# A change to a kernel

A Trainium2 kernel in raw Bass. Each change is traced through the code before it is run; then its result is given, and at the end why.

## The inputs

From the reference program:

~~~python
kernel_name = 'mk_seq_preln_d1_jaxref_r4_b1bb38'
~~~

The reference program's inputs, by name, type and shape:

~~~text
L0_attn_q_x: float32 [4, 2048, 256]
L0_attn_ln1_w: float32 [256]
L0_attn_ln1_b: float32 [256]
L0_attn_wq: float32 [256, 256]
L0_attn_bq: float32 [256]
L0_attn_wk: float32 [256, 256]
L0_attn_bk: float32 [256]
L0_attn_wv: float32 [256, 256]
L0_attn_bv: float32 [256]
L0_attn_wo: float32 [256, 256]
L0_attn_bo: float32 [256]
L0_attn_ln2_w: float32 [256]
L0_attn_ln2_b: float32 [256]
L0_attn_fc_w: float32 [256, 1024]
L0_attn_fc_b: float32 [1024]
L0_attn_proj_w: float32 [1024, 256]
L0_attn_proj_b: float32 [256]
L0_ffn_gate_w: float32 [8, 256]
L0_ffn_gate_b: float32 [8]
L0_ffn_expert_w: float32 [8, 256, 256]
L0_ffn_expert_b: float32 [8, 256]
~~~

## The kernel

This version passes the check below. Parts that the changes do not touch are left out, as marked.

~~~python
import numpy as np
from contextlib import ExitStack
import concourse.bass as bass
from concourse import mybir
BATCH, SEQ, D = 4, 2048, 256
H, HD = 16, 16
MLP = 4 * D
E = 8
TOP = 2
P = 128
NC = D // P
NM = MLP // P
T = 512
SUB = T // P
TILES = BATCH * SEQ // T
PER_BATCH = SEQ // T
RING = 4
XRING = 4
X2RING = 1
SLOTS = 4
NQ = 4
QT = T // NQ
HALF = QT // 2
TB = 2
TA = 2 * TB
BLOCK = TA * H
KG = HALF // (2 * TA)
ROUNDS = 4
TERMS = ((0, 0), (1, 0), (0, 1))
EPS = 1e-5
DEN_EPS = 1e-6
LAG = {"L": 0, "DS": 0, "D1": 0, "X": 0, "DV": 0, "DQ": 0, "DK": 0, "K0": 1, "K1": 1, "VL": 1, "VT": 1, "B0": 1, "Y": 2, "N": 2, "A2": 2, "R": 2, "YB": 2, "SA": 2, "N0": 2,
       "H": 2, "J7": 3, "JA": 3, "XS": 4, "J2": 4, "Z": 4, "E": 4, "F1": 7, "F3": 7, "F4": 7, "FX": 7, "XL": 7, "F2": 7}
FULL = ["L", "XS", "VL", "K0", "M1", "J2", "Y", "M2", "K1", "DS", "M3", "Z", "D1", "N0", "M4", "XL", "X", "J7", "JA", "YB", "E", "VT", "N", "DV", "A2",
        "DQ", "R", "DK", "F1", "H", "F3", "F4", "SA", "B0", "FX", "F2"]
HEAD = ["L", "XS", "VL", "K0", "M1", "J2", "Y", "M2", "K1", "DS", "M3", "Z", "D1", "N0", "M4", "XL", "E", "X", "J7", "JA", "YB", "G", "VT", "N", "DV", "A2",
        "DQ", "R", "DK", "F1", "H", "F3", "F4", "SA", "B0", "FX", "F2"]
def of_round(r):
    return "BC" if r[0] == "M" else r[0], int(r[1]) - 1
def rounds(name):
    out = {}
    for r in range(ROUNDS):
        c, b = {
            "pw_full0": (1, 0), "pw_free0": (1, 0), "pw_full1": (1, 0), "pw_free1": (1, 0), "rest_ready": (2, 0),
            "sa_full0": (0, r % 2 == 0), "sa_free0": (0, r % 2 == 0), "sa_full1": (0, r % 2 == 0), "sa_free1": (0, r % 2 == 0),
            "sc_full": (0, r == 1), "sc_free": (0, r == 1),
            "nd_out": (0, 16 * (r % 2)), "num_in0": (0, 48 * (r == 1)), "num_in1": (0, 48 * (r == ROUNDS - 1)),
        }[name]
        out.update({f"B{r + 1}": int(b), f"C{r + 1}": int(c), f"M{r + 1}": int(b) + int(c)})
    return out
INC = {
    "sa_full0": {"X": 1, "DV": 1, "DK": 1, **rounds("sa_full0")}, "sa_free0": {"X": 1, "DV": 1, "DK": 1, **rounds("sa_free0")},
    "sa_full1": {"X": 1, "DV": 1, "DK": 1, **rounds("sa_full1")}, "sa_free1": {"X": 1, "DV": 1, "DK": 1, **rounds("sa_free1")},
    "sb_full0": {"E": 1, "A2": 1, "F1": 1}, "sb_free0": {"E": 1, "A2": 1, "F1": 1}, "sb_full1": {"E": 1, "A2": 1, "F1": 1}, "sb_free1": {"E": 1, "A2": 1, "F1": 1},
    "pw_full0": {"W1": 1, "WS": 1, "VT": 1, "DQ": 1, "H": 1, "G": 1, **rounds("pw_full0")},
    "pw_free0": {"W1": 1, "WS": 1, "VT": 1, "DQ": 1, "H": 1, "G": 1, **rounds("pw_free0")},
    "pw_full1": {"VT": 1, "DQ": 1, "H": 1, **rounds("pw_full1")},
    "pw_free1": {"VT": 1, "DQ": 1, "H": 1, **rounds("pw_free1")},
    "sc_full": {"B0": 1, **rounds("sc_full")}, "sc_free": {"B0": 1, **rounds("sc_free")},
    "pj_full0": {"J7": 1, "F3": 1, "F2": 1}, "pj_free0": {"JA": 1, "F3": 1, "F2": 1},
    "pj_full1": {"J7": 1, "F3": 1, "F2": 1}, "pj_free1": {"JA": 1, "F3": 1, "F2": 1},
    "x_in": {"L": 16},
    "x2_out": {"XS": 16}, "x2_in": {"XL": 16},
    "var_ready": {"DS": 1, "A2": 1}, "rstd_ready": {"DS": 1, "A2": 1},
# ... lines 65 to 79 left out
    "x_sum": {"P": 1, "FX": 2 * E},
    "choice_ready": {"G": 1}, "chosen_in": {"P": 16, "G": 64},
    "pool_chain": {"YB": 1},
}
PARTS = {"DQ": (0, NC), "DK": (NC, 2 * NC), "DV": (2 * NC, 3 * NC)}
class Place:
    def __init__(self, stage, i, base, rates):
        self.stage, self.i, self.base, self.rates = stage, i, base, rates
        self.t = i - LAG[stage] if stage in LAG else None
    def at(self, name, more=0):
        value = self.base.get(name, 0) + more
        for index, rate in self.rates:
            if rate.get(name, 0):
                value = index * rate[name] + value
        return value
def total(stages):
    out = {}
    for name, by in INC.items():
        out[name] = sum(by.get(s, 0) for s in stages)
    return out
def plus(a, b, times=1):
    return {k: a.get(k, 0) + times * b.get(k, 0) for k in INC}
def walk(eng, run):
    base = total(["P"])
    def stages(names, i, rates):
        nonlocal base
        for s in names:
            run(Place(s, i, base, rates))
            base = plus(base, total([s]))
    def loop(lo, hi, names):
        nonlocal base
        rate = total(names)
        at = base
        with eng.Fori(0, hi - lo) as k:
            stages(names, k + lo, [(k, rate)])
        base = plus(at, rate, hi - lo)
    first = ["L", "DS", "D1", "X", "DV", "DQ", "DK"]
    second = ["K0", "K1", "VL", "VT", "B0"]
    late = ["XS", "J2", "Z", "E"]
    last = ["XL", "F1", "F3", "F4", "FX", "F2"]
    def without(names, *out):
        return [s for s in names if s not in out]
    stages(["DS"], 0, [])
    stages(["L"], 1, [])
    stages(["D1", "W1", "X", "DV", "DQ", "DK"], 0, [])
    stages(["DS", "D1", "VL", "K0", "K1", "X", "DV", "DQ", "DK", "WS", "VT", "B0"], 1, [])
    stages([s.replace("M", "B") for s in without(FULL, "J7", "JA", *late, *last)], 2, [])
    stages(without(FULL, *late, *last), 3, [])
    loop(4, 7, without(FULL, *last))
    at, rate, head = base, total(FULL), total(HEAD)
    epoch = plus(head, rate, PER_BATCH - 1)
    with eng.Fori(0, 2) as e:
        stages(HEAD, e * PER_BATCH + 7, [(e, epoch)])
        with eng.Fori(0, PER_BATCH - 1) as k:
            stages(FULL, e * PER_BATCH + k + 8, [(e, epoch), (k, rate)])
    base = plus(at, epoch, 2)
    stages(HEAD, 15, [])
    stages(without(FULL, *first), 16, [])
    stages(without(FULL, *first, *second), 17, [])
    stages(["XS", "C1", "J2", "C2", "Z", "C3", "C4", "XL", "J7", "JA", "E", "F1", "F3", "F4", "FX", "F2"], 18, [])
    stages(["XS", "J2", "Z", "XL", "E", "G", "F1", "F3", "F4", "FX", "F2"], 19, [])
    loop(20, 23, last)
def build(nc, x, wqkv, wo, fcw, pjw, gw, ew, eb, cols, rows, ident_d, mask_d, out):
    f32 = mybir.dt.float32
    f32r = mybir.dt.float32r
    ALU = mybir.AluOpType
    ACT = mybir.ActivationFunctionType
    AX = mybir.AxisListType.X
    ctx = ExitStack()
    with ctx:
        def sb(name, shape, dt=f32):
            return ctx.enter_context(nc.sbuf_tensor(name, shape, dt))
        def sem(name):
            return ctx.enter_context(nc.semaphore(name))
# ... lines 154 to 160 left out
        NCOL = 4 * NC + 3 * NC + NM
# ... lines 162 to 197 left out
        fqk = sb("fqk", [P, 2 * NC, T])
        kq = sb("kq", [P, 2, 2, H * HALF])
        kd, qd = kq[:, 0], kq[:, 1]
        vb = sb("vb", [P, 2 * NQ * KG, 2 * HD])
        vd = sb("vd", [P, H * HALF])
        am = sb("am", [P, NQ, 512])
        expb, relub = am[:, 0:2], am[:, 2:4]
        nd = sb("nd", [P, NC + 2, T])
        ot = sb("ot", [P, H, QT])
        w_x = nd[:, NC + 1].rearrange("p (c d) -> p c d", c=NC)
        num, den = nd[:, 0:NC], nd[:, NC]
        x1 = sb("x1", [P, SUB, D])
        pb128 = sb("pb128", [P, NC, P])
# ... lines 211 to 219 left out
        choice_i = ctx.enter_context(nc.sbuf_tensor("choice_i", [P, 4], mybir.dt.int32))
        ps = ctx.enter_context(nc.psum_tensor("ps", [P, NQ, 512], f32))
        sa, sb2 = [ps[:, n] for n in range(2)], [ps[:, 2 + n] for n in range(2)]
        pw = [ctx.enter_context(nc.psum_tensor(f"pw{n}", [P, 512], f32))[:, :] for n in range(2)]
        pj = [ctx.enter_context(nc.psum_tensor(f"pj{n}", [P, 512], f32)) for n in range(2)]
        qk_dram = [nc.dram_tensor(f"scratch_{n}", (2, 4 * NQ, D, HALF // 2), f32, kind="Internal").ap() for n in "qk"]
        x2_dram = nc.dram_tensor("scratch_x2", (TILES, P, SUB, D), f32, kind="Internal").ap()
        v_dram = nc.dram_tensor("scratch_v", (D, T), f32, kind="Internal").ap()
        nd_dram = nc.dram_tensor("scratch_nd", (NQ, 2 * HD, H, QT), f32, kind="Internal").ap()
        S = {name: sem(name) for name in INC}
# ... lines 230 to 232 left out
        x0_in = sem("x0_in")
        split_done = sem("split_done")
        x_t = x.rearrange("(n s p) d -> n p s d", s=SUB, p=P)
        out_t = out.rearrange("(n s p) d -> n p s d", s=SUB, p=P)
        block = ctx.enter_context(nc.Block())
        held = sem("held")
        def waiter(eng, own=False):
            def wait(name, value):
                if not isinstance(value, int) or value > 0:
                    eng.wait_ge(S[name], value)
                    if own and not isinstance(value, int):
                        eng.sem_inc(held, 1)
            return wait
        def qk_bank(j):
            return (pw[j], f"pw_full{j}") if j < NC else (sa[j % NC], f"sa_full{j % NC}")
        def more_chosen(eng):
            return eng.value_load(choice_i[0:1, TOP:TOP + 1], min_val=0, max_val=1)
        @block.sync
        def _(sp):
            wait = waiter(sp, own=True)
            sp.dma_start(x_sb[:, 0], x_t[0]).then_inc(x0_in, 16)
            for n, (dst, src) in enumerate([
                (ident[:, :], ident_d), (col[:, :], cols), (w_qkv[:, :, :, :], wqkv), (row[:, :], rows),
                (mask[:, :], mask_d), (w_fc32, fcw), (w_o32, wo), (w_pj32, pjw),
                (w_g[:, :, :], gw),
            ]):
                sp.dma_start(dst, src).then_inc(w_in[n], 16)
            def run(p):
                at = p.at
# ... lines 262 to 269 left out
                if p.stage == "XL":
                    wait("x2_out", at("x2_out"))
                    wait("out_stored", at("out_stored"))
                    sp.dma_start(out_sb[:, :, :], x2_dram[p.t]).then_inc(S["x2_in"], 16)
                if p.stage in ("DQ", "DK"):
                    for n, c in ((0, "q"),) if p.stage == "DQ" else ((1, "k"),):
                        for m in range(NC):
                            wait("f_ready", at("f_ready", m + 1))
                            sp.dma_start(qk_dram[n][p.t % 2].rearrange("u (c p) t -> c p u t", p=P)[m],
                                         fqk[:, NC * n + m].rearrange("p (u t) -> p u t", t=HALF // 2)
                                         ).then_inc(S[f"{c}_out"], 16)
                if p.stage == "VL":
                    wait("v_out", at("v_out"))
                    for u in range(2):
                        wait(f"pw_full{u}", at(f"pw_full{u}"))
                    if isinstance(p.t, int) and p.t == 0:
                        sp.wait_ge(const_done, 4)
                    src = v_dram.rearrange("(h d) (j b v t) -> j b v d h t", d=HD, j=NQ, b=2, v=2)
                    for j in range(NQ):
                        for b in range(2):
                            for v in range(2):
                                sp.dma_start(vd[2 * j + b::2 * NQ].rearrange("p (v h t) -> p v h t", v=2, h=H)[:, v],
# ... lines 292 to 312 left out
                if p.stage == "FX":
                    wait("choice_ready", at("choice_ready"))
                    more = more_chosen(sp)
                    with sp.If(more > 0):
                        with sp.Fori(0, E) as e:
                            sp.wait_ge(S["x_sum"], at("x_sum", 2 * e))
                            sp.sem_inc(held, 1)
                            sp.dma_start(w_x, ew[:, e]).then_inc(S["xw_in"], 16)
                            sp.dma_start(b_e[:, TOP], eb[:, e]).then_inc(S["xw_in"], 16)
                    with sp.Else():
                        sp.sem_inc(S["xw_in"], 32 * E)
                if p.stage == "F2":
                    for u in range(2):
                        wait(f"pj_free{u}", at(f"pj_free{u}", 1))
                    sp.dma_start(out_t[p.t], out_sb[:, :, :]).then_inc(S["out_stored"], 16)
            walk(sp, run)
            sp.wait_ge(S["out_stored"], 16 * (TILES + 1))
        @block.gpsimd
        def _(pool):
            wait = waiter(pool)
            nc.gpsimd.memset(mhalf[:, :], -0.5).then_inc(const_done, 1)
            nc.gpsimd.memset(vd[:, :], 0.0).then_inc(const_done, 1)
            nc.gpsimd.memset(vb[:, :, :], 1.0).then_inc(const_done, 1)
            nc.gpsimd.memset(held_act[:, :], 0.0).then_inc(const_done, 1)
            nc.gpsimd.memset(zero[:, :], 0.0).then_inc(const_done, 1)
            for j in range(NQ):
                nc.gpsimd.memset(den_eps[32 * j:32 * (j + 1)], DEN_EPS).then_inc(const_done, 1)
                pool.wait_ge(const_done, 6 + 2 * j)
                nc.gpsimd.memset(den_eps[32 * j:32 * j + HD], 0.0).then_inc(const_done, 1)
            pool.wait_ge(const_done, 5 + 2 * NQ)
            pool.wait_ge(w_in[3], 16)
            pool.sem_inc(S["s_ready"], 1)
            pool.sem_inc(S["acc_ready"], 1)
            pool.sem_inc(S["out_stored"], 16)
            for name in ("x_mm", "x_ge", "x_sum"):
                pool.sem_inc(S[name], 1)
            pool.sem_inc(S["xw_in"], 16)
            pool.sem_inc(S["chosen_in"], 16)
            def rows_of(lo):
                return row[:, lo:lo + D].unsqueeze(1).broadcast_to([P, SUB, D])
            def run(p):
                at = p.at
                if p.stage == "DS":
                    wait("var_ready", at("var_ready", 1))
                    nc.gpsimd.tensor_tensor(rs1[:, p.t % RING], var2[:, :, :],
                                            mhalf[:, :].rearrange("p (a s) -> p a s", a=2), ALU.pow).then_inc(S["rstd_ready"], 1)
                if p.stage == "YB":
                    wait("y_ready", at("y_ready"))
                    for u in range(2):
                        wait(f"pj_free{u}", at(f"pj_free{u}"))
                    nc.gpsimd.tensor_tensor(x1[:, :, :], x1[:, :, :], rows_of(0), ALU.add).then_inc(S["yb_ready"], 1)
                    slot = x_sb[:, p.t % XRING]
                    nc.gpsimd.tensor_tensor(slot, slot, rows_of(D), ALU.add).then_inc(S["pool_chain"], 1)
                if p.stage == "A2":
                    wait("var_ready", at("var_ready", 1))
                    nc.gpsimd.tensor_tensor(rs[:, :], var2[:, 0], mhalf[:, 0:SUB], ALU.pow).then_inc(S["rstd_ready"], 1)
                if p.stage == "SA":
                    slot = x_sb[:, p.t % XRING]
                    wait("h_ready", at("h_ready"))
                    wait("acc_ready", at("acc_ready"))
                    wait("pool_chain", at("pool_chain"))
                    pool.sem_inc(held, 1)
                    nc.gpsimd.tensor_tensor(slot, slot, x1[:, :, :], ALU.add).then_inc(S["s_ready"], 1)
                if p.stage == "J2":
                    wait("varz_ready", at("varz_ready", 1))
                    nc.gpsimd.tensor_tensor(rsz[:, :], varz[:, :], mhalf[:, 0:SUB], ALU.pow).then_inc(S["rstdz_ready"], 1)
            walk(pool, run)
        @block.scalar
        def _(act):
            wait = waiter(act)
            act.wait_ge(fold_done, 1)
            act.wait_ge(const_done, 5 + 2 * NQ)
            def run(p):
                at = p.at
                if p.stage == "X":
                    wait("rest_ready", at("rest_ready"))
                    wait("acc_ready", at("acc_ready"))
                    for c in range(NC):
                        wait(f"sa_full{c}", at(f"sa_full{c}", 1))
# ... lines 392 to 446 left out
                if p.stage == "G":
# ... lines 448 to 453 left out
                    for n in range(TOP):
                        e = act.value_load(choice_i[0:1, n:n + 1], min_val=0, max_val=E - 1)
                        act.dma_start(w_e[:, n], ew[:, e]).then_inc(S["chosen_in"], 16)
                        act.dma_start(b_e[:, n], eb[:, e]).then_inc(S["chosen_in"], 16)
                if p.stage in ("F1", "F3"):
                    if p.stage == "F3":
                        nc.scalar.activation(held_act[:, 1:2], held_act[:, 0:1], ACT.Gelu)
                    e = 0 if p.stage == "F1" else 1
                    if e == 0:
                        wait("v_out", at("v_out"))
                    wait("chosen_in", at("chosen_in"))
                    wait("acc_ready", at("acc_ready", -NC * e))
                    for m in range(NC):
                        name, bank = (("sb", sb2[m]), ("pj", pj[m][:, :]))[e]
                        wait(f"{name}_full{m}", at(f"{name}_full{m}", 1))
                        nc.scalar.activation((ge, ge3)[e][:, m], bank, ACT.Gelu,
                                             bias=b_e[:, e, m:m + 1]).then_inc(S[f"{name}_free{m}"], 1)
                if p.stage == "FX":
                    more = more_chosen(act)
                    with act.If(more > 0):
                        wait("acc_ready", at("acc_ready"))
                        wait("v_out", at("v_out"))
                        with act.Fori(0, E) as e:
                            for m in range(NC):
                                act.wait_ge(S["x_mm"], at("x_mm", 2 * e + m + 1))
                                nc.scalar.activation(ge[:, m], pj[m][:, :], ACT.Gelu,
                                                     bias=b_e[:, TOP, m:m + 1]).then_inc(S["x_ge"], 1)
                    with act.Else():
                        act.sem_inc(S["x_ge"], 2 * E)
            walk(act, run)
        @block.vector
        def _(dve):
            wait = waiter(dve)
            def run(p):
                at = p.at
                links = [0]
                def link(ins):
                    links[0] += 1
                    ins.then_inc(S["dve_chain"], 1)
                    wait("dve_chain", at("dve_chain", links[0]))
                def transposed(*banks):
                    for name in banks:
                        wait(name, at(name))
                def hold():
                    nc.vector.memset(held_at[:, :], 0.0)
                def stats(src, into):
                    hold()
                    for s in range(SUB):
                        last = nc.vector.bn_stats(stat[:, s], src[:, s])
                    link(last)
                    hold()
                    for s in range(SUB):
                        last = nc.vector.bn_aggr(into[:, s], stat[:, s])
                    link(last)
                def normed(dst, src, mean, rstd):
                    for s in range(SUB):
                        last = nc.vector.tensor_scalar(dst[:, s], src[:, s], mean(s), rstd(s), ALU.subtract, ALU.mult)
                    return last
                if p.stage in ("DS", "D1", "Y"):
                    slot = p.t % XRING
                    m1 = mv1[:, p.t % RING]
                    r1 = rs1[:, p.t % RING]
                if p.stage == "DS":
                    if isinstance(p.t, int) and p.t == 0:
                        dve.wait_ge(x0_in, 16)
                    wait("x_in", at("x_in"))
                    stats(x_sb[:, slot], mv)
                    nc.vector.tensor_copy(m1, mv[:, :, :])
                    nc.vector.tensor_scalar(var2[:, 0], mv[:, :, 1], 1.0 + EPS, EPS * EPS, ALU.mult, ALU.add)
                    nc.vector.tensor_scalar(var2[:, 1], mv[:, :, 1], EPS, None, ALU.add).then_inc(S["var_ready"], 1)
                if p.stage == "D1":
                    wait("rstd_ready", at("rstd_ready"))
                    transposed("sa_full0", "sa_full1")
                    normed(xhat, x_sb[:, slot], lambda s: m1[:, s, 0:1], lambda s: r1[:, 0, s:s + 1]).then_inc(S["xhat_ready"], 1)
                if p.stage == "W1":
                    dve.wait_ge(w_in[1], 16)
                    dve.wait_ge(const_done, 4)
                    wait("pw_full0", at("pw_full0", 1))
                    nc.vector.tensor_tensor(b_qkv, b_qkv, pw[0][:, 0:3 * NC], ALU.add).then_inc(S["pw_free0"], 1)
# ... lines 533 to 538 left out
                    nc.vector.tensor_tensor(b_fc, b_fc, pw[0][:, 0:NM], ALU.add).then_inc(S["pw_free0"], 1)
# ... lines 540 to 551 left out
                if p.stage in ("DQ", "DK"):
                    c = p.stage[1].lower()
                    wait(f"{c}_out", at(f"{c}_out"))
                    for j in range(*PARTS[p.stage]):
# ... lines 556 to 558 left out
                        nc.vector.scalar_tensor_tensor(fqk[:, j], expb[:, j % 2], 1.0, relub[:, j % 2],
                                                       ALU.min, ALU.add).then_inc(S["f_ready"], 1)
                def masked():
                    wait("sc_full", at("sc_full", 1))
                    for j in range(NQ):
                        last = nc.vector.tensor_tensor(am[:, j].rearrange("p (k n) -> p k n", n=BLOCK),
                                                       ps[:, j].rearrange("p (k n) -> p k n", n=BLOCK),
                                                       mask[:, 0:BLOCK].unsqueeze(1).broadcast_to([P, KG, BLOCK]), ALU.mult)
                    last.then_inc(S["sc_free"], 1)
                if p.stage == "B0":
                    wait("f_ready", at("f_ready"))
                    masked()
                elif p.stage[0] in "BCM":
                    parts, r = of_round(p.stage)
                    for u in range(2):
                        if "C" in parts:
                            m = 2 * r + u
                            wait(f"pw_free{u}", at(f"pw_free{u}", 1))
                            nc.vector.tensor_tensor(hidden[:, m % SLOTS, 1], gelub[:, u], hidden[:, m % SLOTS, 0].bitcast(f32),
                                                    ALU.subtract).then_inc(S["rest_ready"], 1)
# ... lines 579 to 585 left out
                def divided(half):
                    def part(tile):
                        return tile.rearrange("p c (j b t) -> p c j b t", j=NQ, b=2)[:, :, :, half]
                    d = part(nd[:, NC:NC + 1])[:, 0]
                    wait(f"num_in{half}", at(f"num_in{half}"))
                    link(nc.vector.reciprocal(d, d))
                    for c in range(NC):
                        n = part(num)[:, c]
                        last = nc.vector.tensor_tensor(n, n, d, ALU.mult)
                    link(last)
# ... lines 596 to 618 left out
                if p.stage == "JA":
# ... lines 620 to 623 left out
                    for u in range(2):
                        wait(f"pj_full{u}", at(f"pj_full{u}"))
                        nc.vector.tensor_tensor(x2[:, 2 * u:2 * u + 2], pj[u][:, :].rearrange("p (s d) -> p s d", d=D),
                                                x_sb[:, p.t % XRING, 2 * u:2 * u + 2], ALU.add).then_inc(S[f"pj_free{u}"], 1)
                if p.stage == "J2":
                    x2 = x2_sb[:, p.t % X2RING]
                    for u in range(2):
                        wait(f"pj_free{u}", at(f"pj_free{u}"))
                    stats(x2, mvz)
                    nc.vector.tensor_scalar(varz[:, :], mvz[:, :, 1], EPS, None, ALU.add).then_inc(S["varz_ready"], 1)
                if p.stage == "Z":
                    x2 = x2_sb[:, p.t % X2RING]
                    wait("rstdz_ready", at("rstdz_ready"))
                    transposed("pw_full0", "pw_full1")
                    normed(z, x2, lambda s: mvz[:, s, 0:1], lambda s: rsz[:, s:s + 1]).then_inc(S["z_ready"], 1)
                if p.stage == "G":
                    for c in range(NC):
                        wait(f"sb_free{c}", at(f"sb_free{c}"))
                    link(nc.vector.reduce_sum(gs[:, 0:NC], pooled[:, :, :], AX))
                    for c in range(NC):
                        last = nc.vector.tensor_copy(pb128[:, c], gs[:, c:c + 1].broadcast_to([P, P]))
                    last.then_inc(S["pool_ready"], 1)
                    wait("pw_full0", at("pw_full0", 1))
                    link(nc.vector.scalar_tensor_tensor(g8[:, LOGIT], pw[0][:, 0:E], 1.0 / SEQ, row[:, 2 * D:2 * D + E],
                                                        ALU.mult, ALU.add))
                    nc.vector.memset(held_at[:, :], 0.0).then_inc(S["pw_free0"], 1)
                    link(nc.vector.max(g8[:, TOP8], g8[:, LOGIT]))
                    nc.vector.tensor_scalar(g8[:, SHIFTED], g8[:, LOGIT], g8[:, TOP8, 0:1], None,
# ... lines 652 to 670 left out
                        last = nc.vector.scalar_tensor_tensor(g8[:, ONE + n], g8[:, RANK], g8[:, RANK8, n:n + 1],
                                                              g8[:, GATE], ALU.is_equal, ALU.mult)
                    link(last)
                    nc.vector.reduce_sum(gtop[:, :], g8[:, ONE:ONE + TOP], AX).then_inc(S["gate_ready"], 1)
                if p.stage == "F1":
                    wait("gate_ready", at("gate_ready"))
                    for m in range(NC):
                        wait(f"sb_free{m}", at(f"sb_free{m}", 1))
                        nc.vector.tensor_scalar(acc[:, m], ge[:, m], gtop[:, 0:1], None, ALU.mult).then_inc(S["acc_ready"], 1)
                if p.stage == "F4":
                    for m in range(NC):
                        wait(f"pj_free{m}", at(f"pj_free{m}"))
                        wait("acc_ready", at("acc_ready", m))
                        nc.vector.scalar_tensor_tensor(acc[:, m], ge3[:, m], gtop[:, 1:2], acc[:, m],
                                                       ALU.mult, ALU.add).then_inc(S["acc_ready"], 1)
                if p.stage == "FX":
                    more = more_chosen(dve)
                    with dve.If(more > 0):
                        with dve.Fori(0, E) as e:
                            for m in range(NC):
                                dve.wait_ge(S["x_ge"], at("x_ge", 2 * e + m + 1))
                                nc.vector.scalar_tensor_tensor(acc[:, m], ge[:, m], g8[:, REST, bass.ds(e, 1)], acc[:, m],
                                                               ALU.mult, ALU.add).then_inc(S["x_sum"], 1)
                    with dve.Else():
                        dve.sem_inc(S["x_sum"], 2 * E)
                if p.stage == "F2":
                    wait("x2_in", at("x2_in"))
                    for u in range(2):
                        wait(f"pj_full{u}", at(f"pj_full{u}", 1))
                        o = out_sb[:, 2 * u:2 * u + 2]
                        nc.vector.tensor_tensor(o, pj[u][:, :].rearrange("p (s d) -> p s d", d=D), o,
                                                ALU.add).then_inc(S[f"pj_free{u}"], 1)
            walk(dve, run)
        @block.tensor
        def _(pe):
            wait = waiter(pe)
            for n in range(3):
                pe.wait_ge(w_in[n], 16)
            features_copied = []
            def run(p):
                at = p.at
                def empty(name, *more):
                    for c in range(2):
                        wait(f"{name}_free{c}", at(f"{name}_free{c}", *more))
                def transposed(bank, src, c):
                    for s in range(SUB):
                        last = nc.tensor.transpose(bank[:, P * s:P * (s + 1)], src[:, s, P * c:P * (c + 1)], ident[:, :])
                    return last
                def transposes(name, banks, src):
                    for c in range(NC):
                        wait(f"{name}_free{c}", at(f"{name}_free{c}"))
                        transposed(banks[c], src, c).then_inc(S[f"{name}_full{c}"], 1)
                def expert(bank, w, m):
                    for c in range(NC):
                        last = nc.tensor.matmul(bank, w[:, c, P * m:P * (m + 1)], zT[:, p.t % RING, c],
                                                start=(c == 0), stop=(c == NC - 1))
                    return last
# ... lines 728 to 765 left out
                def scores(b):
                    wait("sc_free", at("sc_free"))
                    for k in range(KG):
                        for v in range(2):
                            for j in range(NQ):
                                rows = slice(32 * j, 32 * j + HD)
                                cols = slice(BLOCK * KG * v + k, BLOCK * KG * (v + 1), KG)
                                last = nc.tensor.matmul(ps[BLOCK * v:BLOCK * (v + 1), j, BLOCK * k:BLOCK * (k + 1)],
                                                        kd[rows, b, cols], qd[rows, b, cols], start=True, stop=True)
                    last.then_inc(S["sc_full"], 1)
                def weighted(b):
                    wait("sc_free", at("sc_free"))
                    pe.sem_inc(held, 1)
                    for k in range(KG):
                        for v in range(2):
                            rows = slice(BLOCK * v, BLOCK * (v + 1))
                            cols = slice(BLOCK * k, BLOCK * (k + 1))
                            for j in range(NQ):
                                last = nc.tensor.matmul(sa[v][32 * j:32 * j + 32, cols], vb[rows, KG * (2 * j + b) + k],
                                                        am[rows, j, cols], start=True, stop=True)
                            if k == KG - 1:
                                last.then_inc(S[f"sa_full{v}"], 1)
                def down(m):
                    for u in range(2):
                        if m == 0:
                            wait(f"pj_free{u}", at(f"pj_free{u}"))
                    for n, (a, b) in enumerate(TERMS):
                        for u in range(2):
                            for s in range(2):
                                lo = P * (2 * u + s)
                                end = m == NM - 1 and n == len(TERMS) - 1 and s == 1
                                last = nc.tensor.matmul(pj[u][:, D * s:D * (s + 1)], hidden[:, m % SLOTS, a, lo:lo + P], w_pj[:, b, m],
                                                        start=(m == 0 and n == 0 and s == 0), stop=end)
                            if end:
                                last.then_inc(S[f"pj_full{u}"], 1)
                def up(m):
                    bank = m % 2
                    wait(f"pw_free{bank}", at(f"pw_free{bank}"))
                    if m == 0:
                        wait("h_round", at("h_round"))
                        for c in range(NC):
                            wait(f"pw_free{c}", at(f"pw_free{c}"))
                    order = [(a, b, c) for a, cb in ((0, (0, 1)), (1, (0,))) for c in range(NC) for b in cb]
                    for n, (a, b, c) in enumerate(order):
                        last = nc.tensor.matmul(pw[bank], w_fc[:, b, c, P * m:P * (m + 1)], hT[:, a, c],
                                                start=(n == 0), stop=(n == len(order) - 1))
                    last.then_inc(S[f"pw_full{bank}"], 1)
# ... lines 813 to 837 left out
                        wait("rest_ready", at("rest_ready", 1))
                        down(2 * r)
                if p.stage == "J7":
                    wait("rest_ready", at("rest_ready"))
                    down(NM - 1)
                if p.stage == "A2":
                    if isinstance(p.t, int) and p.t == 0:
                        pe.wait_ge(split_done, 6)
                    wait("attnT_ready", at("attnT_ready"))
                    for u in range(2):
                        wait(f"sb_free{u}", at(f"sb_free{u}"))
                        for s in range(2):
                            for c in range(NC):
# ... lines 851 to 862 left out
                if p.stage == "G":
                    wait("pool_ready", at("pool_ready", 1))
                    wait("pw_free0", at("pw_free0"))
                    for c in range(NC):
                        last = nc.tensor.matmul(pw[0][:, 0:E], pb128[:, c], w_g[:, c], start=(c == 0), stop=(c == NC - 1))
                    last.then_inc(S["pw_full0"], 1)
                if p.stage in ("F1", "F3"):
                    wait("chosen_in", at("chosen_in"))
                    e, name, banks = (0, "sb", sb2) if p.stage == "F1" else (1, "pj", [bank[:, :] for bank in pj])
                    for m in range(NC):
                        wait(f"{name}_free{m}", at(f"{name}_free{m}"))
                        expert(banks[m], w_e[:, e], m).then_inc(S[f"{name}_full{m}"], 1)
                if p.stage == "FX":
                    more = more_chosen(pe)
                    with pe.If(more > 0):
                        empty("pj")
                        pe.sem_inc(held, 1)
                        with pe.Fori(0, E) as e:
                            pe.wait_ge(S["xw_in"], at("xw_in", 32 * e + 32))
                            pe.wait_ge(S["x_sum"], at("x_sum", 2 * e))
                            for m in range(NC):
                                expert(pj[m][:, :], w_x, m).then_inc(S["x_mm"], 1)
                        wait("x_sum", at("x_sum", 2 * E))
                    with pe.Else():
                        pe.sem_inc(S["x_mm"], 2 * E)
                if p.stage == "F2":
                    wait("acc_ready", at("acc_ready"))
                    for u in range(2):
                        wait(f"pj_free{u}", at(f"pj_free{u}"))
                        for s in range(2):
                            for m in range(NC):
                                lo = P * (2 * u + s)
                                last = nc.tensor.transpose(pj[u][:, D * s + P * m:D * s + P * (m + 1)],
                                                           acc[:, m, lo:lo + P], ident[:, :])
                        last.then_inc(S[f"pj_full{u}"], 1)
            walk(pe, run)
def kernel(**inputs):
    import concourse.bacc as bacc
    from concourse.bass_utils import run_bass_kernel_spmd
    get = {k.replace("L0_", ""): np.asarray(v) for k, v in inputs.items()}
    def chunks(w):
        return np.moveaxis(w.reshape(-1, P, *w.shape[1:]), 1, 0)
    def heads_inner(w):
        return np.swapaxes(w.reshape(*w.shape[:-1], H, HD), -1, -2).reshape(w.shape)
    arrays = {
        "x": get["attn_q_x"].reshape(BATCH * SEQ, D),
        "wqkv": np.stack([chunks(heads_inner(get["attn_wq"])), chunks(heads_inner(get["attn_wk"])), chunks(get["attn_wv"])], 1),
        "wo": chunks(get["attn_wo"].reshape(H, HD, D).transpose(1, 0, 2).reshape(D, D)),
        "fcw": chunks(get["attn_fc_w"]),
        "pjw": chunks(get["attn_proj_w"]),
        "gw": chunks(get["ffn_gate_w"].T),
        "ew": np.stack([chunks(w.T) for w in get["ffn_expert_w"]], 1),
        "eb": np.stack([chunks(b) for b in get["ffn_expert_b"]], 1),
        "cols": np.concatenate([chunks(heads_inner(get[n]) if n in ("attn_bq", "attn_bk") else get[n]) for n in (
            "attn_ln1_w", "attn_ln1_b", "attn_ln2_w", "attn_ln2_b", "attn_bq", "attn_bk", "attn_bv", "attn_fc_b")], 1),
        "rows": np.tile(np.concatenate([get["attn_bo"], get["attn_proj_b"], get["ffn_gate_b"],
                                         np.arange(E, 0, -1, dtype=np.float32)])[None], (P, 1)),
        "ident": np.eye(P, dtype=np.float32),
        "mask": (np.arange(P)[:, None] % (2 * TB) == np.arange(P)[None] % (2 * TB)).astype(np.float32),
    }
    nc = bacc.Bacc("TRN2", target_bir_lowering=False, num_devices=1)
    maps, args = {}, []
    for name, a in arrays.items():
        a = np.ascontiguousarray(a)
        maps[f"in_{name}"] = a
        args.append(nc.dram_tensor(f"in_{name}", a.shape, mybir.dt.from_np(a.dtype), kind="ExternalInput").ap())
    out = nc.dram_tensor("out", (BATCH * SEQ, D), mybir.dt.float32, kind="ExternalOutput").ap()
    build(nc, *args, out)
    r = run_bass_kernel_spmd(nc, [maps], core_ids=[0])
    return r.results[0]["out"].reshape(BATCH, SEQ, D)
~~~

## The check

Each version is built for the chip and then run in the instruction-level simulator with its race detector on. The run must end, and the outputs must be finite and agree with the reference within bounds. A version can fail by a data race, a semaphore race, a deadlock, NaN or inf, wrong values, a read of memory that it has not written, or a refusal by the build. The simulator fills memory that was never written with NaN and refuses most reads of bytes that still belong to an earlier tile.

## Change 1, to the kernel above

~~~diff
--- before.py
+++ after.py
@@ -29,12 +29,38 @@
 TERMS = ((0, 0), (1, 0), (0, 1))
 EPS = 1e-5
 DEN_EPS = 1e-6
-LAG = {"L": 0, "DS": 0, "D1": 0, "X": 0, "DV": 0, "DQ": 0, "DK": 0, "K0": 1, "K1": 1, "VL": 1, "VT": 1, "B0": 1, "Y": 2, "N": 2, "A2": 2, "R": 2, "YB": 2, "SA": 2, "N0": 2,
-       "H": 2, "J7": 3, "JA": 3, "XS": 4, "J2": 4, "Z": 4, "E": 4, "F1": 7, "F3": 7, "F4": 7, "FX": 7, "XL": 7, "F2": 7}
-FULL = ["L", "XS", "VL", "K0", "M1", "J2", "Y", "M2", "K1", "DS", "M3", "Z", "D1", "N0", "M4", "XL", "X", "J7", "JA", "YB", "E", "VT", "N", "DV", "A2",
-        "DQ", "R", "DK", "F1", "H", "F3", "F4", "SA", "B0", "FX", "F2"]
-HEAD = ["L", "XS", "VL", "K0", "M1", "J2", "Y", "M2", "K1", "DS", "M3", "Z", "D1", "N0", "M4", "XL", "E", "X", "J7", "JA", "YB", "G", "VT", "N", "DV", "A2",
-        "DQ", "R", "DK", "F1", "H", "F3", "F4", "SA", "B0", "FX", "F2"]
+LAG = {"L": 0, "DS": 0, "D1": 0, "X": 0, "DV": 0, "DQ": 0, "DK": 0, "K0": 1, "K1": 1, "VL": 1, "VT": 1, "B0": 1,
+       "Y": 2, "YB": 2, "N0": 2, "N": 2, "A2": 2, "R": 2, "SA": 2, "H": 2, "J7": 3, "JA": 3, "XS": 4, "J2": 4, "Z": 4, "E": 4,
+       "XL": 7, "F1": 7, "F3": 7, "F4": 7, "FX": 7, "F2": 7}
+TAIL = ["DV", "DQ", "DK", "A2", "F1", "R", "F3", "F4", "SA", "H", "B0", "FX", "F2"]
+HEAD_TAIL = ["XL", "E", "X", "J7", "JA", "YB", "G", "VT", "N", *TAIL]
+FULL_TAIL = ["XL", "X", "J7", "JA", "YB", "E", "VT", "N", *TAIL]
+MERGED = ["L", "XS", "VL", "K0", "M1", "J2", "Y", "M2", "K1", "DS", "Z", "M3", "D1", "M4", "N0"]
+EARLY = ["L", "VL", "K0", "M1", "Y", "M2", "K1", "DS", "M3", "D1", "M4", "N0", "X", "J7", "JA", "YB", "VT", "N",
+         "DV", "DQ", "A2", "R", "DK", "SA", "B0", "H"]
+def experts(t):
+    return [f"F1:{t}", f"F3:{t}", f"F4:{t}", f"FX:{t}"]
+def iterations():
+    yield 0, ["DS:0", "L:1", "D1", "W1", "X", "DV", "DQ", "DK"]
+    yield 1, ["DS", "D1", "VL", "K0", "K1", "X", "DV", "DQ", "DK", "L:2", "WS", "VT", "B0"]
+    yield 2, ["VL", "K0", "DS", "D1", "Y", "B1", "X", "DV", "B2", "K1", "DQ", "B3", "B4", "N0", "VT", "DK", "YB", "N",
+              "A2", "R", "SA", "B0", "H"]
+    yield 3, EARLY
+    for i in range(4, 7):
+        yield i, [
+            s for t in EARLY for s in {"L": ["L", "XS"], "Y": ["J2", "Y"], "M3": ["Z", "M3"], "YB": ["YB", "E"]}.get(t, [t])]
+    for i in range(7, TILES):
+        yield i, MERGED + (HEAD_TAIL if i % PER_BATCH == PER_BATCH - 1 else FULL_TAIL)
+    yield 16, ["XS", "VL", "K0", "M1", "J2", "Y", "M2", "K1", "Z", "M3", "M4", "N0", "XL", "J7", "JA", "YB", "E", "VT", "N",
+               "F1", "F3", "F4", "A2", "R", "SA", "B0", "H", "FX", "F2"]
+    yield 17, ["XS", "M1", "J2", "Y", "M2", "Z", "M3", "M4", "N0", "XL", "J7", "JA", "YB", "E", "N",
+               "F1", "F3", "F4", "A2", "R", "SA", "H", "FX", "F2"]
+    yield 18, ["XS", "C1", "J2", "C2", "Z", "C3", "C4", "XL:11", "J7", "JA", "E", "XS:15", "J2:15", "F1:11", "Z:15", "F3:11",
+               "F4:11", "FX:11", "E:15", "F2:11", "G:15", "XL:12"]
+    yield 19, experts(12)
+    for t in range(13, TILES):
+        yield t + 7, [f"F1:{t}", f"F2:{t - 1}", f"XL:{t}", *experts(t)[1:]]
+    yield 23, ["F2:15"]
 def of_round(r):
     return "BC" if r[0] == "M" else r[0], int(r[1]) - 1
 def rounds(name):
@@ -51,11 +77,11 @@
 INC = {
     "sa_full0": {"X": 1, "DV": 1, "DK": 1, **rounds("sa_full0")}, "sa_free0": {"X": 1, "DV": 1, "DK": 1, **rounds("sa_free0")},
     "sa_full1": {"X": 1, "DV": 1, "DK": 1, **rounds("sa_full1")}, "sa_free1": {"X": 1, "DV": 1, "DK": 1, **rounds("sa_free1")},
-    "sb_full0": {"E": 1, "A2": 1, "F1": 1}, "sb_free0": {"E": 1, "A2": 1, "F1": 1}, "sb_full1": {"E": 1, "A2": 1, "F1": 1}, "sb_free1": {"E": 1, "A2": 1, "F1": 1},
-    "pw_full0": {"W1": 1, "WS": 1, "VT": 1, "DQ": 1, "H": 1, "G": 1, **rounds("pw_full0")},
-    "pw_free0": {"W1": 1, "WS": 1, "VT": 1, "DQ": 1, "H": 1, "G": 1, **rounds("pw_free0")},
-    "pw_full1": {"VT": 1, "DQ": 1, "H": 1, **rounds("pw_full1")},
-    "pw_free1": {"VT": 1, "DQ": 1, "H": 1, **rounds("pw_free1")},
+    "sb_full0": {"E": 1, "A2": 1}, "sb_free0": {"E": 1, "A2": 1}, "sb_full1": {"E": 1, "A2": 1}, "sb_free1": {"E": 1, "A2": 1},
+    "pw_full0": {"W1": 1, "WS": 1, "VT": 1, "DQ": 1, "F1": 1, "H": 1, "G": 1, **rounds("pw_full0")},
+    "pw_free0": {"W1": 1, "WS": 1, "VT": 1, "DQ": 1, "F1": 1, "H": 1, "G": 1, **rounds("pw_free0")},
+    "pw_full1": {"VT": 1, "DQ": 1, "F1": 1, "H": 1, **rounds("pw_full1")},
+    "pw_free1": {"VT": 1, "DQ": 1, "F1": 1, "H": 1, **rounds("pw_free1")},
     "sc_full": {"B0": 1, **rounds("sc_full")}, "sc_free": {"B0": 1, **rounds("sc_free")},
     "pj_full0": {"J7": 1, "F3": 1, "F2": 1}, "pj_free0": {"JA": 1, "F3": 1, "F2": 1},
     "pj_full1": {"J7": 1, "F3": 1, "F2": 1}, "pj_free1": {"JA": 1, "F3": 1, "F2": 1},
@@ -83,62 +109,20 @@
 }
 PARTS = {"DQ": (0, NC), "DK": (NC, 2 * NC), "DV": (2 * NC, 3 * NC)}
 class Place:
-    def __init__(self, stage, i, base, rates):
-        self.stage, self.i, self.base, self.rates = stage, i, base, rates
-        self.t = i - LAG[stage] if stage in LAG else None
+    def __init__(self, name, i, base, names):
+        self.stage, _, t = name.partition(":")
+        self.i, self.base = i, base
+        self.t = int(t) if t else i - LAG[self.stage] if self.stage in LAG else None
+        self.sum_pending = self.stage in ("F1", "F2") and names[0].startswith("F1") and names[1].startswith("F2")
     def at(self, name, more=0):
-        value = self.base.get(name, 0) + more
-        for index, rate in self.rates:
-            if rate.get(name, 0):
-                value = index * rate[name] + value
-        return value
-def total(stages):
-    out = {}
-    for name, by in INC.items():
-        out[name] = sum(by.get(s, 0) for s in stages)
-    return out
-def plus(a, b, times=1):
-    return {k: a.get(k, 0) + times * b.get(k, 0) for k in INC}
-def walk(eng, run):
-    base = total(["P"])
-    def stages(names, i, rates):
-        nonlocal base
-        for s in names:
-            run(Place(s, i, base, rates))
-            base = plus(base, total([s]))
-    def loop(lo, hi, names):
-        nonlocal base
-        rate = total(names)
-        at = base
-        with eng.Fori(0, hi - lo) as k:
-            stages(names, k + lo, [(k, rate)])
-        base = plus(at, rate, hi - lo)
-    first = ["L", "DS", "D1", "X", "DV", "DQ", "DK"]
-    second = ["K0", "K1", "VL", "VT", "B0"]
-    late = ["XS", "J2", "Z", "E"]
-    last = ["XL", "F1", "F3", "F4", "FX", "F2"]
-    def without(names, *out):
-        return [s for s in names if s not in out]
-    stages(["DS"], 0, [])
-    stages(["L"], 1, [])
-    stages(["D1", "W1", "X", "DV", "DQ", "DK"], 0, [])
-    stages(["DS", "D1", "VL", "K0", "K1", "X", "DV", "DQ", "DK", "WS", "VT", "B0"], 1, [])
-    stages([s.replace("M", "B") for s in without(FULL, "J7", "JA", *late, *last)], 2, [])
-    stages(without(FULL, *late, *last), 3, [])
-    loop(4, 7, without(FULL, *last))
-    at, rate, head = base, total(FULL), total(HEAD)
-    epoch = plus(head, rate, PER_BATCH - 1)
-    with eng.Fori(0, 2) as e:
-        stages(HEAD, e * PER_BATCH + 7, [(e, epoch)])
-        with eng.Fori(0, PER_BATCH - 1) as k:
-            stages(FULL, e * PER_BATCH + k + 8, [(e, epoch), (k, rate)])
-    base = plus(at, epoch, 2)
-    stages(HEAD, 15, [])
-    stages(without(FULL, *first), 16, [])
-    stages(without(FULL, *first, *second), 17, [])
-    stages(["XS", "C1", "J2", "C2", "Z", "C3", "C4", "XL", "J7", "JA", "E", "F1", "F3", "F4", "FX", "F2"], 18, [])
-    stages(["XS", "J2", "Z", "XL", "E", "G", "F1", "F3", "F4", "FX", "F2"], 19, [])
-    loop(20, 23, last)
+        return self.base[name] + more
+def walk(run):
+    base = {name: by.get("P", 0) for name, by in INC.items()}
+    for i, names in iterations():
+        for name in names:
+            place = Place(name, i, base, names)
+            run(place)
+            base = {sem: value + INC[sem].get(place.stage, 0) for sem, value in base.items()}
 def build(nc, x, wqkv, wo, fcw, pjw, gw, ew, eb, cols, rows, ident_d, mask_d, out):
     f32 = mybir.dt.float32
     f32r = mybir.dt.float32r
@@ -201,7 +185,8 @@
         vb = sb("vb", [P, 2 * NQ * KG, 2 * HD])
         vd = sb("vd", [P, H * HALF])
         am = sb("am", [P, NQ, 512])
-        expb, relub = am[:, 0:2], am[:, 2:4]
+        elu = sb("elu", [P, 4, T])
+        expb, relub = elu[:, 0:2], elu[:, 2:4]
         nd = sb("nd", [P, NC + 2, T])
         ot = sb("ot", [P, H, QT])
         w_x = nd[:, NC + 1].rearrange("p (c d) -> p c d", c=NC)
@@ -236,12 +221,10 @@
         out_t = out.rearrange("(n s p) d -> n p s d", s=SUB, p=P)
         block = ctx.enter_context(nc.Block())
         held = sem("held")
-        def waiter(eng, own=False):
+        def waiter(eng):
             def wait(name, value):
-                if not isinstance(value, int) or value > 0:
+                if value > 0:
                     eng.wait_ge(S[name], value)
-                    if own and not isinstance(value, int):
-                        eng.sem_inc(held, 1)
             return wait
         def qk_bank(j):
             return (pw[j], f"pw_full{j}") if j < NC else (sa[j % NC], f"sa_full{j % NC}")
@@ -249,7 +232,7 @@
             return eng.value_load(choice_i[0:1, TOP:TOP + 1], min_val=0, max_val=1)
         @block.sync
         def _(sp):
-            wait = waiter(sp, own=True)
+            wait = waiter(sp)
             sp.dma_start(x_sb[:, 0], x_t[0]).then_inc(x0_in, 16)
             for n, (dst, src) in enumerate([
                 (ident[:, :], ident_d), (col[:, :], cols), (w_qkv[:, :, :, :], wqkv), (row[:, :], rows),
@@ -282,7 +265,7 @@
                     wait("v_out", at("v_out"))
                     for u in range(2):
                         wait(f"pw_full{u}", at(f"pw_full{u}"))
-                    if isinstance(p.t, int) and p.t == 0:
+                    if p.t == 0:
                         sp.wait_ge(const_done, 4)
                     src = v_dram.rearrange("(h d) (j b v t) -> j b v d h t", d=HD, j=NQ, b=2, v=2)
                     for j in range(NQ):
@@ -325,7 +308,7 @@
                     for u in range(2):
                         wait(f"pj_free{u}", at(f"pj_free{u}", 1))
                     sp.dma_start(out_t[p.t], out_sb[:, :, :]).then_inc(S["out_stored"], 16)
-            walk(sp, run)
+            walk(run)
             sp.wait_ge(S["out_stored"], 16 * (TILES + 1))
         @block.gpsimd
         def _(pool):
@@ -376,7 +359,7 @@
                 if p.stage == "J2":
                     wait("varz_ready", at("varz_ready", 1))
                     nc.gpsimd.tensor_tensor(rsz[:, :], varz[:, :], mhalf[:, 0:SUB], ALU.pow).then_inc(S["rstdz_ready"], 1)
-            walk(pool, run)
+            walk(run)
         @block.scalar
         def _(act):
             wait = waiter(act)
@@ -464,7 +447,7 @@
                     wait("chosen_in", at("chosen_in"))
                     wait("acc_ready", at("acc_ready", -NC * e))
                     for m in range(NC):
-                        name, bank = (("sb", sb2[m]), ("pj", pj[m][:, :]))[e]
+                        name, bank = (("pw", pw[m]), ("pj", pj[m][:, :]))[e]
                         wait(f"{name}_full{m}", at(f"{name}_full{m}", 1))
                         nc.scalar.activation((ge, ge3)[e][:, m], bank, ACT.Gelu,
                                              bias=b_e[:, e, m:m + 1]).then_inc(S[f"{name}_free{m}"], 1)
@@ -480,7 +463,7 @@
                                                      bias=b_e[:, TOP, m:m + 1]).then_inc(S["x_ge"], 1)
                     with act.Else():
                         act.sem_inc(S["x_ge"], 2 * E)
-            walk(act, run)
+            walk(run)
         @block.vector
         def _(dve):
             wait = waiter(dve)
@@ -514,7 +497,7 @@
                     m1 = mv1[:, p.t % RING]
                     r1 = rs1[:, p.t % RING]
                 if p.stage == "DS":
-                    if isinstance(p.t, int) and p.t == 0:
+                    if p.t == 0:
                         dve.wait_ge(x0_in, 16)
                     wait("x_in", at("x_in"))
                     stats(x_sb[:, slot], mv)
@@ -566,7 +549,6 @@
                                                        mask[:, 0:BLOCK].unsqueeze(1).broadcast_to([P, KG, BLOCK]), ALU.mult)
                     last.then_inc(S["sc_free"], 1)
                 if p.stage == "B0":
-                    wait("f_ready", at("f_ready"))
                     masked()
                 elif p.stage[0] in "BCM":
                     parts, r = of_round(p.stage)
@@ -634,7 +616,7 @@
                 if p.stage == "Z":
                     x2 = x2_sb[:, p.t % X2RING]
                     wait("rstdz_ready", at("rstdz_ready"))
-                    transposed("pw_full0", "pw_full1")
+                    transposed("pw_full0", "pw_full1", "sb_full0", "sb_full1")
                     normed(z, x2, lambda s: mvz[:, s, 0:1], lambda s: rsz[:, s:s + 1]).then_inc(S["z_ready"], 1)
                 if p.stage == "G":
                     for c in range(NC):
@@ -674,8 +656,10 @@
                     nc.vector.reduce_sum(gtop[:, :], g8[:, ONE:ONE + TOP], AX).then_inc(S["gate_ready"], 1)
                 if p.stage == "F1":
                     wait("gate_ready", at("gate_ready"))
+                    for u in range(2):
+                        wait(f"pj_full{u}", at(f"pj_full{u}", int(p.sum_pending)))
                     for m in range(NC):
-                        wait(f"sb_free{m}", at(f"sb_free{m}", 1))
+                        wait(f"pw_free{m}", at(f"pw_free{m}", 1))
                         nc.vector.tensor_scalar(acc[:, m], ge[:, m], gtop[:, 0:1], None, ALU.mult).then_inc(S["acc_ready"], 1)
                 if p.stage == "F4":
                     for m in range(NC):
@@ -700,7 +684,7 @@
                         o = out_sb[:, 2 * u:2 * u + 2]
                         nc.vector.tensor_tensor(o, pj[u][:, :].rearrange("p (s d) -> p s d", d=D), o,
                                                 ALU.add).then_inc(S[f"pj_free{u}"], 1)
-            walk(dve, run)
+            walk(run)
         @block.tensor
         def _(pe):
             wait = waiter(pe)
@@ -775,7 +759,6 @@
                     last.then_inc(S["sc_full"], 1)
                 def weighted(b):
                     wait("sc_free", at("sc_free"))
-                    pe.sem_inc(held, 1)
                     for k in range(KG):
                         for v in range(2):
                             rows = slice(BLOCK * v, BLOCK * (v + 1))
@@ -841,7 +824,7 @@
                     wait("rest_ready", at("rest_ready"))
                     down(NM - 1)
                 if p.stage == "A2":
-                    if isinstance(p.t, int) and p.t == 0:
+                    if p.t == 0:
                         pe.wait_ge(split_done, 6)
                     wait("attnT_ready", at("attnT_ready"))
                     for u in range(2):
@@ -868,7 +851,7 @@
                     last.then_inc(S["pw_full0"], 1)
                 if p.stage in ("F1", "F3"):
                     wait("chosen_in", at("chosen_in"))
-                    e, name, banks = (0, "sb", sb2) if p.stage == "F1" else (1, "pj", [bank[:, :] for bank in pj])
+                    e, name, banks = (0, "pw", pw) if p.stage == "F1" else (1, "pj", [bank[:, :] for bank in pj])
                     for m in range(NC):
                         wait(f"{name}_free{m}", at(f"{name}_free{m}"))
                         expert(banks[m], w_e[:, e], m).then_inc(S[f"{name}_full{m}"], 1)
@@ -886,7 +869,7 @@
                     with pe.Else():
                         pe.sem_inc(S["x_mm"], 2 * E)
                 if p.stage == "F2":
-                    wait("acc_ready", at("acc_ready"))
+                    wait("acc_ready", at("acc_ready", -NC if p.sum_pending else 0))
                     for u in range(2):
                         wait(f"pj_free{u}", at(f"pj_free{u}"))
                         for s in range(2):
@@ -895,7 +878,7 @@
                                 last = nc.tensor.transpose(pj[u][:, D * s + P * m:D * s + P * (m + 1)],
                                                            acc[:, m, lo:lo + P], ident[:, :])
                         last.then_inc(S[f"pj_full{u}"], 1)
-            walk(pe, run)
+            walk(run)
 def kernel(**inputs):
     import concourse.bacc as bacc
     from concourse.bass_utils import run_bass_kernel_spmd
~~~

### Trace

**Step 1. The diff, in order.**
- LAG reflowed; FULL/HEAD replaced by TAIL, MERGED, EARLY and `iterations()`. Stage order changes in every iteration after 0.
- INC: F1 leaves `sb_full/free` and joins `pw_full0/1`, `pw_free0/1`.
- `Place` takes `name:t` and adds `sum_pending`; `walk` is unrolled, so all waits are integers.
- New `elu` [P,4,T]; `expb, relub` leave `am`.
- `waiter` loses `own` and `held`; the `p.t == 0` tests are simplified.
- ACT and PE F1 use `pw[m]`.
- DVE B0 loses `wait("f_ready")`; Z gains `sb_full0/1`; F1 gains `pj_full` waits and uses `pw_free`.
- PE `weighted` loses a `held` increment; F2 waits `acc_ready` with -NC when pending.

**Step 2. Does `Place` evaluate?** Iteration 23 is `["F2:15"]`, and `names[1]` would be out of range. `names[0].startswith("F1")` is false there, so `and` stops first. Iteration 19 starts F1:12, F3:12, hence not pending. Iterations 20 to 22 start F1:t, F2:t-1, hence pending. Stages such as W1, C1 and B1 have no LAG and get `t = None`. `base[name]` has a key for every INC name.

**Step 3. Is each tile handled once?** L runs as L:1, L:2, then 3 to 15, with tile 0 loaded by `x0_in`. XS, J2, Z and E run at iterations 4 to 18 for tiles 0 to 14, and tile 15 is appended inside 18. F1 covers 0 to 10 in iterations 7 to 17, then 11, 12 and 13 to 15. F2 covers 0 to 11, then 12, 13, 14 in iterations 20 to 22, and 15 in 23. XL matches: 0 to 10, 11, 12, 13 to 15. G occurs at 7, 11, 15 and in 18, each after the E of the batch's last tile and before that batch's first F1.

**Step 4. F1 and F2 interleaved, iteration 20.** Let A be the `acc_ready` count before F1:13. PE F1 fills pw after `pw_free`. PE F2:12 waits `acc_ready` at (A+NC)-NC = A, which F4:12 has supplied, then transposes `acc` into pj. DVE F1 waits `pj_full` at base+1, exactly F2:12's increment, before overwriting `acc`. Is this a cycle? PE F2 needs nothing from DVE F1:13, and its `pj_free` values were earned by F3:12. DVE F2 then adds pj into `out_sb`, SP stores it, and XL:13 waits `out_stored`. No cycle, and the `acc` overwrite is ordered. If FX:12 was taken, its last writes to `acc` are covered by PE's `wait("x_sum", at("x_sum", 2 * E))` ahead of F2.

**Step 5. Can ACT F1:13 overwrite `ge` while DVE FX:12 reads it?** `acc_ready` does not count FX. ACT F1 also waits `pw_full{m}` at base+1, though, and PE reaches that matmul only after its FX wait on `x_sum`. This closes through PE. `ge3` for F3:13 waits A, so F4:12 has read it.

**Step 6. F1 in the pw banks.** The neighbours on pw are DQ before and H after, with G on pw[0] in head iterations. PE waits `pw_free{m}` at base, ACT waits `pw_full` at base+1 and increments `pw_free`, and DVE waits `pw_free` at base+1. Both halves of INC include F1. PE write and ACT read in one bank are therefore separated by semaphores. `up(0)` also waits both `pw_free`. The sb banks lose a user, and scores at B0 follows A2 either way.

**Step 7. Is removing B0's `f_ready` safe?** It kept `masked` from overwriting `expb/relub` in `am`. These now live in `elu`, so of the other engines' accesses to `am` only weighted's reads matter. `masked` waits `sc_full`, from scores issued on PE after weighted; the PSUM page of the Trainium skill says matmuls start and complete in program order. In iteration 2, B2 masks half 1 into `am`, and DQ runs before B3 reads it. With the old alias that would clobber `am`; `elu` is what makes the order legal. `elu` is written by ACT before DVE reads it (lines 556 to 558 left out: run).

**Step 8. Space.** `elu` costs 4·512·4 = 8192 bytes per partition. Much of the allocation is left out, so the total cannot be formed; this remains a risk.

**Step 9. Iteration 2's order.** B1 is weighted(0), B2 scores(1), B3 weighted(1), by the `sc` and `sa` rates. K1 comes after B2, so half 1 of `kd/qd` was consumed. DQ:2 writes `qk_dram` parity 0, whose tile 0 loads scores(1) consumed on PE earlier. VT writes `vb` after B3. X and DV use sa between B1 and B2; the later scores need sa free by a wait in lines 813 to 837 (left out: run). DV:2 stores `v_dram` before VT:1 has consumed VL:1. Does that race? Iteration 1 already has VL, DV, VT in that order, and its store needs an ordering; it is not printed (left out: run).

**Step 10. The z buffer and zT.** Iteration 18 runs Z:15 after E:14 with no R or H between. The added `sb_full0/1` makes DVE wait for E:14's transposes of `z`. In iteration 4 the count holds the A2 increments of 2 and 3, all issued earlier on PE, so nothing hangs. E:15 writes `zT` slot 3, which F1:11, F3:11 and FX:11 read; E:15 is later in PE order and ACT's copy follows `sb_full`, so the reads are done.

**Step 11. SA before H.** SA waits `h_ready` at base. If R increments it, the order is sound, since R precedes SA in each list; H would only read. The INC line is left out: run. F4 precedes SA, so `acc_ready` can be met.

**Step 12. G:15 against FX:11's load of `choice_i`.** PE G follows PE FX, and DVE writes the choice after `pw_full0`. ACT E:15 follows ACT FX and DVE waits `sb_free`. SP's load needs an order from lines 652 to 670 (left out: run); in the old iteration 19, too, no printed line tied SP to G. XL:12 now comes after G, so a wait on `x2_in` there would cover less.

**Step 13. Stage moves left.** N0 after M4 touches half 0, while the last round's load fills half 1, and `divided(0)` slices half 0 only. DQ next to DK also stood in iterations 0 and 1. Iteration 18's JA precedes XS:15 and J2:15, and Z:14 precedes JA on DVE.

**Step 14. Weighing.** No printed line yields a certain fault. The possible faults rest on unseen lines, among them space for `elu`, the `v_dram` store order, and SP's choice load. The riskiest new access is DVE F1:13's overwrite of `acc` ahead of F2:12's sum, closed by `wait(f"pj_full{u}", at(f"pj_full{u}", int(p.sum_pending)))`. The forecast is a pass.

Verdict before the run: it passes the check (chance of passing: 72 in 100).

### Result

The version passed the check. It also gave the right result on a Trainium2 chip.

## Why change 1 passed

A near version failed with a data race:

~~~text
RaceCondition: Single-core race (core 0)
WRITE(am) without proper synchronization with prior op WRITE(am) which is DVE instruction #84, but this WRITE is only synchronized with DVE instructions through #79.
Prior Instruction I-4568 : DVE TensorTensor wait:S[sc_full]>=2 out=[dt.float32@am_set:[[2048, 128], [1, 512]]] in=[dt.float32@ps_set:[[2048, 128], [1, 512]], dt.float32@mask_set:[[128, 128], [0, 8], [1, 64]]] op=AluOpType.mult 
Current Instruction I-2232 : ACT Activation wait:S[f_ready]>=7 out=[dt.float32@am_set:[[2048, 128], [1, 512]]] in=[dt.float32@pw0_set:[[512, 128], [1, 512]], dt.float32@col_set+8:[[22, 128], [1, 1]], 1, 0] func=ActivationFunctionType.Exp 
~~~

From that version to this one:

~~~diff
--- before.py
+++ after.py
@@ -186,5 +186,6 @@
         vd = sb("vd", [P, H * HALF])
         am = sb("am", [P, NQ, 512])
-        expb, relub = am[:, 0:2], am[:, 2:4]
+        elu = sb("elu", [P, 4, T])
+        expb, relub = elu[:, 0:2], elu[:, 2:4]
         nd = sb("nd", [P, NC + 2, T])
         ot = sb("ot", [P, H, QT])
@@ -549,5 +550,4 @@
                     last.then_inc(S["sc_free"], 1)
                 if p.stage == "B0":
-                    wait("f_ready", at("f_ready"))
                     masked()
                 elif p.stage[0] in "BCM":
~~~

It could most easily have broken in iteration 2: `"X", "DV", "B2", "K1", "DQ", "B3"`. B2's `masked()` fills all four slices of `am`; B3's `weighted` reads them later. DQ's ELU temporaries are written in between. `elu = sb("elu", [P, 4, T])` gives them their own bytes.

The near version kept `expb, relub = am[:, 0:2], am[:, 2:4]`. Its message fits this place. `S[sc_full]>=2` is B2: one increment from iteration 1's B0, plus one. `S[f_ready]>=7` with `pw0` and Exp fits tile 2's first DQ: DQ and DK give two each per tile, so eight before it, and the seventh frees `expb` slice 0. Neither that count nor the PE work DQ follows (scores, not yet B3) covers the mask write, DVE #84. B0's `wait("f_ready", ...)` orders only a later mask after earlier ELU reads.

In the starting kernel DQ followed M4. PE's `weighted` waited `sc_free` before DQ's matmul, and ACT drained that bank, likely after its `pw_full`. With `elu`, B0's wait guards no shared bytes. The rule, that data dependencies between different engines need a wait, is on a skill page; the message applies it, here to two writes of the same memory. The near version on the chip: not run.

The trace in hindsight. The forecast was right. Step 7 decided it: it named `am`, iteration 2, DQ before B3, and `elu` as what makes that order legal. Step 14 ranks the `acc` overwrite as riskiest instead; its closing line holds, but the near run failed at step 7's place. Two statements are too wide, without bearing on the verdict. Step 1 says that all waits are integers; the waits inside the FX loops, such as `at("x_sum", 2 * e)`, still take the loop index. Step 6 names DQ before and H after F1 on pw; that holds for iterations 7 to 15, while in 16 VT, and in 17 and 18 the fourth round, comes before F1. Steps 7, 8, 9, 11 and 12 rested in part on left-out lines. The pass settles that `elu` fits and that the build accepts it; the race detector reported nothing on the `v_dram` store order, R before SA, or SP's load of `choice_i`, though which lines order them is not printed.

To carry over. When stages are reordered, list every buffer that two stages share by aliasing, and check whether a writer now falls between another stage's write and its read; a wait placed for the old order may guard only the other direction.
